# A change to a kernel

A Trainium2 kernel in raw Bass. Each change is traced through the code before it is run; then its result is given, and at the end why.

## The inputs

From the reference program:

~~~python
kernel_name = 'mk_gnn_preln_d2_gnn_r8_703ef8'
~~~

The reference program's inputs, by name, type and shape:

~~~text
x: float32 [6250, 256]
src: int32 [106250]
dst: int32 [106250]
edge_weight: float32 [106250]
L0_gnn_ln6_g: float32 [256]
L0_gnn_ln6_b: float32 [256]
L0_gnn_W6: float32 [256, 256]
L0_gnn_b6: float32 [256]
L0_gnn_ln7_g: float32 [256]
L0_gnn_ln7_b: float32 [256]
L0_gnn_W7: float32 [256, 256]
L0_gnn_b7: float32 [256]
L0_gnn_Wp: float32 [256, 256]
L0_gnn_bp: float32 [256]
L1_gnn_gat_W: float32 [256, 256]
L1_gnn_att_src: float32 [4, 64]
L1_gnn_att_dst: float32 [4, 64]
L1_gnn_gat_bias: float32 [256]
L1_gnn_prelu1_a: float32 [256]
L1_gnn_Wq: float32 [256, 256]
L1_gnn_bq: float32 [256]
L1_gnn_Wk: float32 [256, 256]
L1_gnn_bk: float32 [256]
L1_gnn_Wv: float32 [256, 256]
L1_gnn_bv: float32 [256]
L1_gnn_Wskip: float32 [256, 256]
L1_gnn_bskip: float32 [256]
L1_gnn_prelu2_a: float32 [256]
~~~

## The kernel

This version passes the check below. Parts that the changes do not touch are left out, as marked.

~~~python
from contextlib import ExitStack
import concourse.bass as bass
from concourse import mybir
F32 = mybir.dt.float32
I32 = mybir.dt.int32
I16 = mybir.dt.int16
ALU = mybir.AluOpType
ACT = mybir.ActivationFunctionType
P = 128
N = 6250
E = 106250
D = 256
H = 4
# ... lines 14 to 19 left out
NP = NT * P
NW = NP + P
ROW = 260
RW = D + 1
AGW = 264
# ... lines 25 to 51 left out
    both = eng.value_load(m.ctw[0:1, bass.ds(g * TW + TW - 1, 1)]) & TABLE_BITS
# ... lines 53 to 64 left out
def hold(m, eng):
    eng.sem_inc(m.held[str(eng.engine)], 1)
# ... lines 67 to 73 left out
def prepare(nc, m, a):
    TB = 4
    NTB = NGW // TB
    A = 8
# ... lines 78 to 82 left out
    with ExitStack() as c:
# ... lines 84 to 86 left out
        psW = c.enter_context(nc.psum_tensor("in_psW", [TB * A, 2, 512], F32))
# ... lines 88 to 122 left out
        rows = lambda t_: t_[0:NP, :].rearrange("(t p) n -> p t n", p=P)
# ... lines 124 to 129 left out
        def _(pool):
# ... lines 131 to 134 left out
            nc.gpsimd.memset(m.ident[:], 0.0).then_inc(s_set, 1)
            pool.wait_ge(s_set, 1)
            nc.gpsimd.affine_select(out=m.ident[:], in_=m.ident[:], compare_op=ALU.not_equal, fill=1.0,
# ... lines 138 to 150 left out
        def _(sp):
# ... lines 152 to 157 left out
            for k, n in enumerate(m.ROWS):
                sp.dma_start(m.rows[:, k, :], a[n].partition_broadcast(P)).then_inc(s_w, 16)
# ... lines 160 to 166 left out
            with nc.allow_non_contiguous_dma(reason="the blocks of a group's own rows and columns"):
# ... lines 168 to 187 left out
            for j in range(NLB):
# ... lines 189 to 192 left out
                sp.dma_start(rows(m.t1)[:, batch(j), :], h[:, batch(j), :]).then_inc(s_st, 16)
# ... lines 194 to 197 left out
        def _(dve):
# ... lines 199 to 213 left out
            y.chain(nc.vector.scalar_tensor_tensor(loF[:], hiF[:], -float(B), m.relW[:, 0:NC], ALU.mult, ALU.add))
            dve.wait_ge(s_set, 1)
            for t in range(NTB):
# ... lines 217 to 224 left out
                nc.vector.tensor_tensor(hi[:, t % 2], hi[:, t % 2], each(m.wF[:, 0:NC], A), ALU.mult).then_inc(s_hi, 1)
# ... lines 226 to 247 left out
            y.chain(nc.vector.scalar_tensor_tensor(cw[:, :, 5], xbw[:], 64.0, nww[:], ALU.mult, ALU.add))
            nc.vector.tensor_scalar(m.steps[:], m.iota[:, 0:NT], float(P), None, ALU.mult)
            nc.vector.memset(m.rcolW[:, NGW:NGW + 1], 0.0)
# ... lines 251 to 287 left out
            def factors(j, part_, s_sd, s_nm):
                dve.wait_ge(s_sd, j + 1)
                y.chain(nc.vector.reciprocal(r[:, part_], sd[:, part_]))
                nc.vector.scalar_tensor_tensor(nm[:, part_], mv[:, part_, :, 0], -1.0, r[:, part_], ALU.mult, ALU.mult).then_inc(s_nm, 1)
# ... lines 292 to 295 left out
            def affine(j):
                dve.wait_ge(s_nrm2, j + 1)
                y.chain(nc.vector.tensor_tensor(h[:, batch(j), :], h[:, batch(j), :],
                                                m.row("g6").unsqueeze(1).broadcast_to([P, LB, D]), ALU.mult))
# ... lines 300 to 322 left out
            nc.vector.tensor_tensor(disT[:], disT[:], posT[:], ALU.mult).then_inc(s_dis, 1)
# ... lines 324 to 327 left out
            for j in range(NLB):
                if j not in ON_ACT:
                    nc.vector.tensor_tensor(h[:, batch(j), :], h[:, batch(j), :],
                                            dis[:, batch(j)].unsqueeze(2).broadcast_to([P, LB, D]), ALU.mult).then_inc(s_scd, 1)
# ... lines 332 to 338 left out
            y.chain(nc.vector.tensor_scalar(m.mk01[:, :, 0, 1:UW], lastE[:, :, 0:UW - 1], -BIG, None, ALU.mult))
            y.chain(nc.vector.tensor_scalar(m.mk01[:, :, 1, 1:UW], lastE[:, :, 0:UW - 1][:, :, ::-1], -BIG, None, ALU.mult))
            for j, e in ((0, 0), (1, UW - 1)):
                y.chain(nc.vector.tensor_tensor(m.mkFL[:, :, j, :], rel, rel[:, :, e:e + 1].broadcast_to([P, NGW, UW]), ALU.not_equal))
            y.chain(nc.vector.tensor_scalar(m.mkFL[:], m.mkFL[:], -BIG, None, ALU.mult))
# ... lines 344 to 348 left out
            y.chain(nc.vector.tensor_tensor(mks[:, 0, 0:P], con[:], sgl[:], ALU.mult))
            y.chain(nc.vector.tensor_tensor(mks[:, 1, 0:P], nex[:], sgl[:], ALU.mult))
            y.chain(nc.vector.tensor_copy(mks[:, 2, 0:P], con[:]))
            nc.vector.tensor_scalar(mks[:], mks[:], -1.0, BIG, ALU.add, ALU.mult).then_inc(s_seg, 1)
            dve.wait_ge(s_rel2, 1)
            nc.vector.tensor_scalar(m.rcolW[:, 0:NGW], pt[:, 2, 0:NGW], m.iotap[:, 0:1], None, ALU.is_equal).then_inc(s_seg, 1)
# ... lines 355 to 361 left out
            for k in range(2):
                nc.vector.tensor_scalar(m.wqk[:, k, :], pt[:, 2 + k, 0:D + 1], float(D) ** -0.5, None, ALU.mult)
            dve.wait_ge(s_pw, 3)
            y.chain(nc.vector.tensor_scalar(m.bqk[:], pt[0:1, 1, 0:D + 1], float(D) ** -0.5, None, ALU.mult))
        @block.tensor
        def _(pe):
# ... lines 368 to 370 left out
            for t in range(NTB):
                pe.wait_ge(s_lo, t + 1)
                pe.wait_ge(s_hi, t + 1)
                to = psW[:, t // 8, t % 8 * TB * B:(t % 8 + 1) * TB * B]
# ... lines 375 to 381 left out
            for c_ in range(NCH):
                n_ = min(P, NC - c_ * P)
                to = psX[0:n_, c_ * P:c_ * P + P] if c_ < 4 else psD[0:n_, (c_ - 3) * P:(c_ - 2) * P]
                last = nc.tensor.transpose(to, m.relW[:, c_ * P:c_ * P + n_], m.ident[:])
# ... lines 386 to 412 left out
            nc.tensor.transpose(psD[:, 0:NT], disT[:], m.ident[0:NT, 0:NT]).then_inc(s_dT, 1)
# ... lines 414 to 423 left out
        def _(act):
            for j in range(NLB):
                act.dma_start(h[:, batch(j), :], rows(a["x"])[:, batch(j), :]).then_inc(s_x[j], 16)
            for k, (n0, n1) in enumerate(((0, 8), (8, NTB))):
                act.wait_ge(s_mm, n1)
                nc.scalar.activation(sums[:, n0:n1].rearrange("p t g b -> p (t g b)"),
                                     psW[:, k, 0:(n1 - n0) * TB * B], ACT.Copy).then_inc(s_sums, 1)
# ... lines 431 to 439 left out
            def first_half(j):
                normalise(j, 0, ACT.Relu, s_nm1, s_nrm1)
                act.wait_ge(s_nrm1, j + 1)
                act.dma_start(rows(m.h0)[:, batch(j), 0:D], h[:, batch(j), :]).then_inc(s_h0[j], 16)
# ... lines 444 to 463 left out
            with nc.allow_non_contiguous_dma(reason="a column of the records"):
                act.dma_start(rows(m.h0)[:, :, D], dis[:]).then_inc(s_col, 16)
# ... lines 466 to 471 left out
def gcn_layer(nc, m, tag, layer):
# ... lines 473 to 478 left out
    with ExitStack() as c:
        sb = lambda n, s, d=F32: c.enter_context(nc.sbuf_tensor(tag + n, s, d))
        sem = semaphores(nc, c, tag)
        psb = lambda n: c.enter_context(nc.psum_tensor(tag + n, [P, 512], F32))
        G = sb("G", [P, NBW, UW, D])
        oh, scol = sb("oh", [P, UW, P]), sb("scol", [P, 1])
# ... lines 485 to 494 left out
        (s_zero, s_oh, s_ohu, s_scol, s_agg, s_ev, s_done, s_own, s_add, s_chain, s_turn, s_lt, s_prod,
         s_hid, s_turn2, s_lt2, s_prod2, s_var, s_dev, s_rd, s_nrm, s_turn3, s_lt3, s_prod3, s_res, s_st) = (sem(n) for n in (
             "zero", "oh", "ohu", "scol", "agg", "ev", "done", "own", "add", "chain", "turn", "lt", "prod",
# ... lines 498 to 548 left out
        def _(dve):
            y = Tally(dve, s_chain)
            def spread(k, w, q):
                dve.wait_ge(s_ohu, w * UW + (q + 1) * QW)
                hold(m, dve)
                for u in range(q * QW, q * QW + QW):
                    nc.vector.tensor_scalar(oh[:, u, :], m.iota[:], relx[:, u:u + 1], wx[:, u:u + 1],
                                            ALU.is_equal, ALU.mult).then_inc(s_oh, 1)
            def node(n, between):
                dve.wait_ge(s_own, n * LD + LD)
                dve.wait_ge(s_ev, n + 1)
# ... lines 560 to 567 left out
                y.chain(nc.vector.scalar_tensor_tensor(o1, psO[:, 0:D], dis, bias, ALU.mult, ALU.add))
# ... lines 569 to 581 left out
                if layer == 1:
# ... lines 583 to 585 left out
                    y.chain(nc.vector.tensor_tensor(rd[:], rd[:], dis, ALU.mult))
                    y.chain(nc.vector.tensor_scalar(nb[:], src, mv[:, 0:1], rd[:, 0:1], ALU.subtract, ALU.mult))
                    y.chain(nc.vector.tensor_tensor(nb[:], nb[:], m.row("g7"), ALU.mult))
                    nc.vector.scalar_tensor_tensor(o2[:], m.row("c7"), dis, nb[:], ALU.mult, ALU.add).then_inc(s_res, 1)
# ... lines 590 to 596 left out
            with dve.Fori(0, NGW) as k:
                nwin, past = load_pack(nc, m, dve, k)
                base = past + k
                with dve.Fori(0, nwin) as i:
# ... lines 601 to 607 left out
                    def between():
                        nc.vector.tensor_tensor(scol[:], m.rcolW[:, bass.ds(k, 1)], m.first[:, bass.ds(i, 1)],
                                                ALU.mult).then_inc(s_scol, 1)
# ... lines 611 to 617 left out
        def _(pe):
            def turn(n, src, ready, done):
                pe.wait_ge(ready, n + 1)
                hold(m, pe)
                nc.tensor.transpose(psT[:, 0:P], src[:, 0:P], m.ident[:])
                nc.tensor.transpose(psT[:, P:2 * P], src[:, P:2 * P], m.ident[:]).then_inc(done, 1)
# ... lines 624 to 645 left out
            with pe.Fori(0, NGW // NBW) as t:
                for b in range(NBW):
                    nwin, past = load_pack(nc, m, pe, t * NBW + b)
                    base = past + (t * NBW + b)
                    with pe.Fori(0, nwin) as i:
                        w = base + i
                        for u in range(UW):
                            for j in between.get(u, ()):
                                step(w, j)
                            if u == 0:
                                pe.wait_ge(s_ev, w + 1)
                                hold(m, pe)
                            if u == UW - 1:
                                pe.wait_ge(s_scol, w + 1)
                                nc.tensor.matmul(ps[0:1, 0:D], scol[:], stage[:], start=False, stop=False)
                            if u % QW == 0:
                                pe.wait_ge(s_g[b][u // QW], t * (16 * QW) + 16 * QW)
                                pe.wait_ge(s_oh, w * UW + u + QW)
                            last = nc.tensor.matmul(ps[:, 0:D], oh[:, u, :], G[:, b, u, :], start=(u == 0), stop=(u == UW - 1))
                            if u % QW == QW - 1 and u < UW - 1:
                                last.then_inc(s_ohu, QW)
                        last.then_inc(s_ohu, QW)
                        for j in behind:
                            step(w, j)
            base, = load_wide(nc, m, pe, NGW, ("base",))
            for j in range(2 if layer == 1 else 6):
                step(base, j)
        @block.scalar
        def _(act):
            def evict(n, r, ready, done):
                act.wait_ge(ready, n + 1)
                hold(m, act)
                nc.scalar.activation(lt[:, r, :], psT[:, 0:D], ACT.Copy).then_inc(done, 1)
            def node(n):
                evict(n, 0, s_turn, s_lt)
                if layer == 2:
                    evict(n, 1, s_turn2, s_lt2)
                act.wait_ge(s_var, n + 1)
                hold(m, act)
                nc.scalar.activation(sd[:], mv[:, 1:2], ACT.Sqrt, bias=m.eps[:, 0:1]).then_inc(s_dev, 1)
                if layer == 2:
                    evict(n, 2, s_turn3, s_lt3)
            def result(n):
                act.wait_ge(s_rd, n + 1)
                act.wait_ge(s_st, n * ST + ST)
                act.wait_ge(s_prod3, n + 1)
                hold(m, act)
                nc.scalar.activation(t3[:], psG[:, 0:AGW], ACT.Copy, scale=rd[:, 0:1]).then_inc(s_res, 1)
            act.wait_ge(s_zero, 1)
            act.sem_inc(s_ev, 1)
            with act.Fori(0, NGW) as k:
                nwin, past = load_pack(nc, m, act, k)
                base = past + k
                with act.Fori(0, nwin) as i:
                    w = base + i
                    node(w)
                    act.wait_ge(s_ohu, (w + 2) * UW)
                    hold(m, act)
                    nc.scalar.activation(stage[:], ps[:, 0:D], ACT.Copy).then_inc(s_ev, 1)
                    if layer == 2:
                        result(w)
                act.sem_inc(s_done, 1)
            base, = load_wide(nc, m, act, NGW, ("base",))
            node(base)
            if layer == 2:
                result(base)
def gat_layer(nc, m):
    tag = "g3_"
    LD, ST, NQ = 16, 48, UW // QW
    GL = UW * 16
    SW = HC + 1
    with ExitStack() as c:
        sb = lambda n, s, d=F32: c.enter_context(nc.sbuf_tensor(tag + n, s, d))
        sem = semaphores(nc, c, tag)
        psb = lambda n, s: c.enter_context(nc.psum_tensor(tag + n, s, F32))
        G, Gp = sb("G", [P, NBW, UW, AGW]), sb("Gp", [P, 2, UW, AGW])
        oh, ohT = sb("oh", [P, 2, UW, P]), sb("ohT", [P, UW, P])
        relx, relz, scol, stage = sb("relx", [P, UW]), sb("relz", [P, UW]), sb("scol", [P, H]), sb("stage", [P, AGW])
        win, winx, mkr = sb("win", [P, 2, H]), sb("winx", [P, H]), sb("mkr", [H, 2, 3 * (P + 1)])
        relb = sb("relb", [P, 2, UW * P], I16)
        L, F, W, M, W2 = (sb(n, [P, H, UW]) for n in ("L", "F", "W", "M", "W2"))
        T, z, mkx = sb("T", [P, 2, H, UW]), sb("z", [P, H, UW + 1]), sb("mkx", [P, 2, H, UW])
        run, In, Lb, Out = sb("run", [H, P + 1]), sb("In", [H, P]), sb("Lb", [H, P + 1]), sb("Out", [H, P])
        pf, rec, e = sb("pf", [1, H]), sb("rec", [P, AGW]), sb("e", [P, 2, H])
        v, v2, t4, lt, q_ = sb("v", [P, D]), sb("v2", [P, D]), sb("t4r", [P, RW]), sb("lt", [P, 2, P]), sb("q", [P, RW])
        skip = sb("skip", [P, D])
        mx, ls, m2, ab, sm, rs = (sb(n, [P, H]) for n in ("mx", "ls", "m2", "ab", "sm", "rs"))
        psA, psP, ps, psN, psO, psR = (psb("psA", [P, 512]), psb("psP", [P, 512]), psb("ps", [P, 512]), psb("psN", [P, 512]),
                                       psb("psO", [P, 512]), psb("psR", [P, 512]))
        psW, psK = psb("psW", [P, 512]), psb("psK", [P, 512])
        psB = psR[:, 256:256 + 2 * H].rearrange("p (j h) -> p j h", j=2)
        psF = psR[:, 272:272 + H]
        p = psP[:, 0:H * UW].rearrange("p (h u) -> p h u", h=H)
        s_g = [sem(f"gath{b}") for b in range(NBW)]
        s_mk = [sem(f"mk{b}") for b in range(2)]
        s_win = [sem(f"win{b}") for b in range(2)]
        s_rb = [sem(f"rb{b}") for b in range(2)]
        (s_zero, s_relx, s_oh, s_hT, s_pa, s_aq, s_pw, s_agx, s_ev, s_scol, s_pf, s_mkx, s_L, s_F, s_s1, s_rt, s_run, s_Lb, s_In,
         s_s2, s_cpy, s_bt, s_edge, s_W2, s_M, s_z, s_exp, s_lastM, s_gp, s_xch, s_xoh, s_xpa, s_xpu, s_xwin, s_own,
         s_node, s_ex, s_exn, s_e, s_used, s_red, s_x1, s_turn, s_lt, s_prod, s_res, s_st) = (sem(n) for n in (
             "zero", "relx", "oh", "hT", "pa", "aq", "pw", "agx", "ev", "scol", "pf", "mkx", "L", "F", "s1", "rt", "run", "Lb", "In",
             "s2", "cpy", "bt", "edge", "W2", "M", "z", "exp", "lastM", "gp", "xch", "xoh", "xpa", "xpu", "xwin", "own",
             "node", "ex", "exn", "e", "used", "red", "x1", "turn", "lt", "prod", "res", "st"))
        block = c.enter_context(nc.Block())
        heads = lambda t_: t_.rearrange("p u (h c) -> p u h c", h=H)
        uh = lambda t_: t_.rearrange("p h u -> p u h")
        flat = lambda t_: t_.rearrange("p h u -> p (h u)")
        cols = lambda t_, k: t_[:, bass.ds(k * UW, UW)]
        KN = 9
        def passes(eng, body):
            body(0, 0, 0, 0, None)
            with nc.Fori(0, (NGW - 1) // NLOOP, engines=bass.OrderedEngineSet([eng.engine]), hint_back_edge=True) as t:
                past = None
                for j in range(1, NLOOP + 1):
                    past = body(t * NLOOP + j, t * (NLOOP // NBW) + j // NBW, t * (NLOOP // 2) + j // 2, j % NBW, past)
            past = None
            for k in range((NGW - 1) // NLOOP * NLOOP + 1, NGW + 1):
                past = body(k, k // NBW, k // 2, k % NBW, past)
        def parts(k):
            if not isinstance(k, int):
                return True, True, True
            return k < NGW, k >= 1, k + 1 < NGW
        @block.gpsimd
        def _(pool):
            nc.gpsimd.memset(run[:], -BIG)
            nc.gpsimd.memset(Lb[:], -BIG)
            nc.gpsimd.memset(t4[:], 1.0)
            nc.gpsimd.memset(stage[:], 0.0).then_inc(s_zero, 1)
            for g in range(NGW):
                b = g % NBW
                if g >= NBW:
                    pool.wait_ge(s_gp, (g - NBW + 1) * NQ)
                for u in range(UW):
                    pool.indirect_dma_start(G[:, b, u, :], None, m.t3, IOA(ap=m.srcI[:, g * UW + u:g * UW + u + 1],
                                                                           axis=0)).then_inc(s_g[b], 16)
        @block.sync
        def _(sp):
            def load(start):
                sp.dma_start(rec[:], m.t3[bass.ds(start, P), :]).then_inc(s_own, 16)
            def store(n, start):
                sp.wait_ge(s_res, n + 1)
                sp.wait_ge(s_st, n * ST + ST)
                hold(m, sp)
                sp.dma_start(m.t4[bass.ds(start, P), :], t4[:]).then_inc(s_st, 16)
                sp.dma_start(m.qk[bass.ds(start, P), :], q_[:]).then_inc(s_st, 16)
                sp.dma_start(m.sk[bass.ds(start, P), :], skip[:]).then_inc(s_st, 16)
            def turn(n, start, before):
                sp.wait_ge(s_used, n + 1)
                hold(m, sp)
                load(start)
                store(n, before)
            def places(k, b):
                sp.dma_start(relb[:, b % 2, :], m.relrow[bass.ds(k * (UW * P), UW * P)].partition_broadcast(P)).then_inc(s_rb[b % 2], 16)
            def window(k, r):
                d0, = load_wide(nc, m, sp, k, ("d0",))
                sp.dma_start(win[:, r, :], m.t3[bass.ds(d0, P), ROW:AGW]).then_inc(s_win[r], 16)
            def row_masks(k, r):
                sp.dma_start(mkr[:, r, :], m.rmask[bass.ds(k * (3 * (P + 1)), 3 * (P + 1))].partition_broadcast(H)).then_inc(s_mk[r], 16)
            def body(k, kq, kh, b, past):
                logits, agg, lead = parts(k)
                if lead:
                    if agg:
                        sp.wait_ge(s_s2, k)
                        hold(m, sp)
                    row_masks(k + 1, (b + 1) % 2)
                if not isinstance(k, int) or k + 2 < NGW:
                    sp.wait_ge(s_pa, k + 1)
                    hold(m, sp)
                    window(k + 2, b % 2)
                if logits:
                    d0, = load_wide(nc, m, sp, k, ("d0",))
                    nwin, xb = load_pack(nc, m, sp, k)
# ... lines 818 to 847 left out
        def _(dve):
# ... lines 849 to 876 left out
            def node_maxima(n):
                y.at(n * KN)
                dve.wait_ge(s_own, n * LD + LD)
                dve.wait_ge(s_ev, n + 1)
# ... lines 881 to 884 left out
                y.chain(nc.vector.tensor_scalar(mx[:], sums[:, :, HC], 0.0, -BIG, ALU.is_equal, ALU.mult))
                y.k += 1
                nc.vector.scalar_tensor_tensor(ls[:], ls[:], 0.2, ls[:], ALU.mult, ALU.max).then_inc(s_node, 1)
                y.chain(nc.vector.tensor_tensor(mx[:], mx[:], stage[:, ROW:AGW], ALU.add))
                y.chain(nc.vector.tensor_tensor(m2[:], mx[:], ls[:], ALU.max))
                nc.vector.tensor_tensor(e[:, 0], mx[:], m2[:], ALU.subtract)
                nc.vector.tensor_tensor(e[:, 1], ls[:], m2[:], ALU.subtract).then_inc(s_ex, 1)
            def node_factors(n):
                y.at(n * KN + 5)
                sums = hv(stage[:, 0:ROW])
                dve.wait_ge(s_exn, n + 1)
                hold(m, dve)
                y.chain(nc.vector.tensor_tensor(ab[:], sums[:, :, HC], e[:, 0], ALU.mult))
                y.chain(nc.vector.scalar_tensor_tensor(sm[:], ab[:], 1e-16, e[:, 1], ALU.add, ALU.add))
                y.chain(nc.vector.reciprocal(rs[:], sm[:]))
                nc.vector.tensor_tensor(e[:], e[:], rs[:].unsqueeze(1).broadcast_to([P, 2, H]), ALU.mult).then_inc(s_e, 1)
            def node_rows(n):
                y.at(n * KN + 8)
                sums = hv(stage[:, 0:ROW])
                dve.wait_ge(s_e, n + 1)
                dve.wait_ge(s_used, n + 1)
                hold(m, dve)
                for h in range(H):
                    last = nc.vector.scalar_tensor_tensor(v[:, h * HC:h * HC + HC], sums[:, h, 0:HC], e[:, 0, h:h + 1],
                                                          v2[:, h * HC:h * HC + HC], ALU.mult, ALU.add)
                last.then_inc(s_red, 1)
                dve.wait_ge(s_red, n + 1)
                hold(m, dve)
                y.chain(nc.vector.tensor_tensor(v[:], v[:], m.row("gat_bias"), ALU.add))
            def node_prelu(n):
                dve.wait_ge(s_st, n * ST + ST)
                hold(m, dve)
                nc.vector.scalar_tensor_tensor(t4[:, 0:D], v[:], 0.0, m.row("prelu1"), ALU.min, ALU.mult).then_inc(s_x1, 1)
                dve.wait_ge(s_x1, n * 2 + 1)
                hold(m, dve)
                nc.vector.scalar_tensor_tensor(t4[:, 0:D], v[:], 0.0, t4[:, 0:D], ALU.max, ALU.add).then_inc(s_x1, 1)
            def node_all(n):
                node_maxima(n)
                node_factors(n)
                node_rows(n)
                node_prelu(n)
            def logits_more(k, b, nwin, xb, xb1):
                hold(m, dve)
                with dve.If(nwin > 1):
                    with dve.Fori(1, nwin) as i:
                        dve.wait_ge(s_agx, xb1 + 1)
                        hold(m, dve)
                        extra_turned(b, i, xb + xb1 + i - 1)
                        dve.wait_ge(s_xpa, xb + i + 1)
                        hold(m, dve)
                        nc.vector.tensor_tensor(uh(L[:]), uh(L[:]), psA[:, 0:H * UW].rearrange("p (u h) -> p u h", h=H),
                                                ALU.add).then_inc(s_xpu, 1)
                        dve.wait_ge(s_xpu, xb + i)
                        hold(m, dve)
            def aggregate_more(k, nwin, xb, filled, scored):
                hold(m, dve)
                with dve.If(nwin > 1):
                    with dve.Fori(1, nwin) as i:
                        dve.wait_ge(s_agx, xb + i)
                        dve.wait_ge(s_pa, scored)
                        hold(m, dve)
                        extra_hot(k, i, filled + i - 1, xb + i - 1)
                        node_all(xb + k + i)
                        hold(m, dve)
            def weigh(b, q):
                us = slice(q * QW, q * QW + QW)
                part = lambda t_: heads(t_[:, :, 0:ROW])[:, us, :, 0:HC]
                nc.vector.tensor_tensor(part(Gp[:, b % 2]), part(G[:, b]), uh(p)[:, us].unsqueeze(3).broadcast_to([P, QW, H, HC]),
                                        ALU.mult).then_inc(s_gp, 1)
            def body(k, kq, kh, b, past):
                logits, agg, lead = parts(k)
                r = b % 2
                nwin, xb = load_pack(nc, m, dve, k)
                nwin1, xb1, n1 = 1, 0, 0
                if agg:
                    nwin1, xb1 = past or load_pack(nc, m, dve, k - 1)
                    n1 = xb1 + (k - 1)
                if logits:
                    dve.wait_ge(s_g[b], kq * GL + GL)
                    dve.wait_ge(s_pa, k + 1)
# ... lines 965 to 975 stand in the diff
                    nc.vector.scalar_tensor_tensor(L[:], L[:], 0.2, L[:], ALU.mult, ALU.max).then_inc(s_L, 1)
                if lead:
                    dve.wait_ge(s_oh, k * NQ + NQ)
                    hold(m, dve)
                    nc.vector.tensor_copy(relx[:], cols(m.relW, k + 1)).then_inc(s_relx, 1)
                if logits:
                    dve.wait_ge(s_mkx, k + 1)
                    dve.wait_ge(s_L, k * 2 + 2)
                    hold(m, dve)
                    nc.vector.tensor_tensor_scan(flat(F[:]), flat(mkx[:, 0]), flat(L[:]), -BIG, ALU.add, ALU.max).then_inc(s_F, 1)
                    dve.wait_ge(s_F, k + 1)
                    hold(m, dve)
                    nc.vector.tensor_tensor_scan(flat(W[:])[:, ::-1], flat(mkx[:, 1]), flat(F[:])[:, ::-1], -BIG,
                                                 ALU.add, ALU.max).then_inc(s_s1, 1)
                if agg:
                    node_maxima(n1)
                if lead:
                    if agg:
                        dve.wait_ge(s_agx, xb1 + 1)
# ... lines 995 to 1000 stand in the diff
                    hold(m, dve)
                    nc.vector.tensor_tensor_scan(run[:, 1:P + 1], mkr[:, r, 0:128], psR[0:H, P:2 * P], run[:, 0:1],
                                                 ALU.add, ALU.max).then_inc(s_run, 1)
                    nc.vector.tensor_tensor_scan(Lb[:, 0:P][:, ::-1], mkr[:, r, 129:257][:, ::-1], psR[0:H, 0:P][:, ::-1], -BIG,
                                                 ALU.add, ALU.max).then_inc(s_Lb, 1)
                    dve.wait_ge(s_run, k + 1)
                    hold(m, dve)
                    nc.vector.tensor_tensor(In[:], run[:, 0:P], mkr[:, r, 258:386], ALU.add).then_inc(s_In, 1)
                    dve.wait_ge(s_Lb, k + 1)
                    hold(m, dve)
                    nc.vector.tensor_tensor(Out[:], Lb[:, 1:P + 1], mkr[:, r, 259:387], ALU.add).then_inc(s_s2, 1)
                    dve.wait_ge(s_In, k + 1)
                    hold(m, dve)
                    nc.vector.tensor_copy(run[:, 0:1], run[:, P:P + 1]).then_inc(s_cpy, 1)
                if agg:
                    node_factors(n1)
                if lead:
                    dve.wait_ge(s_relx, k + 2)
                    for q in range(NQ):
                        one_hot(k + 1, b + 1, q)
                if logits:
                    dve.wait_ge(s_bt, k + 1)
                    hold(m, dve)
                    edge = m.mkFL[:, bass.ds(k, 1)].rearrange("p a j u -> p (a j) u")
                    nc.vector.tensor_tensor(T[:], edge.unsqueeze(2).broadcast_to([P, 2, H, UW]),
                                            psB.unsqueeze(3).broadcast_to([P, 2, H, UW]), ALU.add).then_inc(s_edge, 1)
                    dve.wait_ge(s_edge, k + 1)
                    if agg:
                        dve.wait_ge(s_lastM, k)
                    hold(m, dve)
                    nc.vector.tensor_tensor(W2[:], T[:, 0], W[:], ALU.max).then_inc(s_W2, 1)
                    dve.wait_ge(s_W2, k + 1)
                    hold(m, dve)
                    nc.vector.tensor_tensor(M[:], W2[:], T[:, 1], ALU.max).then_inc(s_M, 1)
                    dve.wait_ge(s_M, k + 1)
                    dve.wait_ge(s_cpy, k + 1)
                    hold(m, dve)
                    nc.vector.tensor_tensor(z[:, :, 0:UW], L[:], M[:], ALU.subtract)
                    nc.vector.tensor_tensor(z[:, :, UW], psB[:, 0], M[:, :, 0], ALU.subtract).then_inc(s_z, 1)
                if agg:
                    node_rows(n1)
                    node_prelu(n1)
                    aggregate_more(k - 1, nwin1, xb1, xb + nwin - 1 + xb1, k + 2 if lead else NGW)
                if logits:
                    if not (isinstance(k, int) and k < 2):
                        dve.wait_ge(s_aq, (k - 1) * NQ)
                    if agg:
                        dve.wait_ge(s_agx, xb1 + 1)
                    hold(m, dve)
                    nc.vector.tensor_tensor(Gp[:, r, :, ROW:AGW], uh(M[:]),
                                            cols(m.lastE, k).unsqueeze(2).broadcast_to([P, UW, H]), ALU.mult).then_inc(s_lastM, 1)
                    dve.wait_ge(s_exp, k + 1)
                    hold(m, dve)
                    for q in range(NQ):
                        weigh(b, q)
                return nwin, xb
            dve.wait_ge(s_zero, 1)
            dve.sem_inc(s_agx, 1)
            nc.vector.tensor_copy(relx[:], m.relW[:, 0:UW]).then_inc(s_relx, 1)
            dve.wait_ge(s_relx, 1)
            for q in range(NQ):
                turned_hot(0, 16, q)
            for q in range(NQ):
                one_hot(0, 0, q)
            passes(dve, body)
            base, = load_wide(nc, m, dve, NGW, ("base",))
            node_all(base)
        @block.tensor
        def _(pe):
            def score(k, kh, b, q):
                if q == 0:
                    pe.wait_ge(s_win[b % 2], kh * 16 + 16)
                pe.wait_ge(s_hT, k * NQ + q + 1)
                hold(m, pe)
                for u in range(q * QW, q * QW + QW):
                    last = nc.tensor.matmul(psA[:, u * H:u * H + H], ohT[:, u, :], win[:, b % 2, :], start=True, stop=True)
                if q == NQ - 1:
                    last.then_inc(s_pa, 1)
            def node_turn(n):
                pe.wait_ge(s_x1, n * 2 + 2)
                hold(m, pe)
                for j in range(2):
                    last = nc.tensor.transpose(psN[:, j * P:j * P + P], t4[:, j * P:j * P + P], m.ident[:])
                last.then_inc(s_turn, 1)
                nc.tensor.matmul(psW[:], m.ident[:], m.rows[:, 0:2, :], start=True, stop=True)
            def node_multiply(n):
                pe.wait_ge(s_lt, n + 1)
                hold(m, pe)
                for j in range(2):
                    nc.tensor.matmul(psO[:, 0:RW], lt[:, j, :], m.wqk[:, j, :], start=(j == 0), stop=False)
                nc.tensor.matmul(psO[:, 0:RW], m.ones[0:1, :], m.bqk[:], start=False, stop=True)
                for j in range(2):
                    nc.tensor.matmul(psK[:, 0:D], lt[:, j, :], m.wsk[:, j, :], start=(j == 0), stop=False)
                nc.tensor.matmul(psK[:, 0:D], m.ones[0:1, :], m.bsk[:], start=False, stop=True).then_inc(s_prod, 1)
            def body(k, kq, kh, b, past):
                logits, agg, lead = parts(k)
                b1 = (b - 1) % 2
                nwin1, xb1, n1 = 1, 0, 0
                if agg:
                    nwin1, xb1 = past or load_pack(nc, m, pe, k - 1)
                    n1 = xb1 + (k - 1)
                def add(q):
                    if q == 0:
                        pe.wait_ge(s_ev, n1 + 1)
                        pe.wait_ge(s_pw, k)
                    pe.wait_ge(s_gp, (k - 1) * NQ + q + 1)
                    hold(m, pe)
                    for u in range(q * QW, q * QW + QW):
                        if u == UW - 1:
                            pe.wait_ge(s_scol, k)
                            for h in range(H):
                                nc.tensor.matmul(ps[0:1, h * SW:h * SW + SW], scol[:, h:h + 1], stage[:, h * SW:h * SW + SW],
                                                 start=False, stop=False)
                        last = nc.tensor.matmul(ps[:, 0:AGW], oh[:, b1, u, :], Gp[:, b1, u, :], start=(u == 0), stop=(u == UW - 1))
                    last.then_inc(s_aq, 1)
                if agg:
# ... lines 1117 to 1123 stand in the diff
                        with pe.Fori(1, nwin) as i:
                            e0 = xb + i - 1
                            pe.wait_ge(s_xoh, xb + xb1 + i)
                            hold(m, pe)
                            pe.wait_ge(s_xwin, e0 * 16 + 16)
                            hold(m, pe)
                            for u in range(UW):
                                last = nc.tensor.matmul(psA[:, u * H:u * H + H], ohT[:, u, :], winx[:], start=True, stop=True)
                            last.then_inc(s_xpa, 1)
                if agg:
                    add(0)
                if logits:
                    pe.wait_ge(s_s1, k + 1)
                    hold(m, pe)
                    nc.tensor.transpose(psR[0:H, 0:P], W[:, :, 0], m.ident[:])
                    nc.tensor.transpose(psR[0:H, P:2 * P], W[:, :, UW - 1], m.ident[:]).then_inc(s_rt, 1)
                if agg:
                    for q in range(1, NQ):
                        add(q)
                if logits:
                    pe.wait_ge(s_s2, k + 1)
                    hold(m, pe)
                    nc.tensor.transpose(psB[:, 0], In[:], m.ident[0:H, 0:H])
                    nc.tensor.transpose(psB[:, 1], Out[:], m.ident[0:H, 0:H]).then_inc(s_bt, 1)
                if lead:
# ... lines 1149 to 1155 stand in the diff
                if agg:
                    with pe.If(nwin1 > 1):
                        with pe.Fori(1, nwin1) as i:
                            pe.wait_ge(s_ev, n1 + i + 1)
                            pe.wait_ge(s_xoh, xb + nwin - 1 + xb1 + i)
                            hold(m, pe)
                            for u in range(UW):
                                last = nc.tensor.matmul(ps[:, 0:AGW], ohT[:, u, :], Gp[:, b1, u, :], start=(u == 0), stop=(u == UW - 1))
                            last.then_inc(s_agx, 1)
                            node_turn(n1 + i)
                            node_multiply(n1 + i)
                return nwin, xb
            for q in range(NQ):
                score(0, 0, 0, q)
            passes(pe, body)
            base, = load_wide(nc, m, pe, NGW, ("base",))
            node_turn(base)
            node_multiply(base)
        @block.scalar
        def _(act):
            def node_exp(n):
                act.wait_ge(s_ex, n + 1)
                hold(m, act)
                nc.scalar.activation(e[:], e[:], ACT.Exp).then_inc(s_exn, 1)
            def node_own(n):
                act.wait_ge(s_e, n + 1)
                hold(m, act)
                for h in range(H):
                    last = nc.scalar.activation(v2[:, h * HC:h * HC + HC], rec[:, h * SW:h * SW + HC], ACT.Copy, scale=e[:, 1, h:h + 1])
                last.then_inc(s_used, 1)
            def node_evict(n):
                act.wait_ge(s_turn, n + 1)
                hold(m, act)
                nc.scalar.activation(lt[:].rearrange("p j e -> p (j e)"), psN[:, 0:D], ACT.Copy).then_inc(s_lt, 1)
            def node_result(n):
                act.wait_ge(s_st, n * ST + ST)
                act.wait_ge(s_prod, n + 1)
                hold(m, act)
                nc.scalar.activation(q_[:], psO[:, 0:RW], ACT.Copy)
                nc.scalar.activation(skip[:], psK[:, 0:D], ACT.Copy).then_inc(s_res, 1)
            def finish(n):
                act.wait_ge(s_red, n + 1)
                hold(m, act)
                nc.scalar.activation(stage[:], ps[:, 0:AGW], ACT.Copy).then_inc(s_ev, 1)
            def masks(k):
                nc.scalar.activation(mkx[:], m.mk01[:, bass.ds(k, 1)].rearrange("p a j u -> p (a j) u")
                                     .unsqueeze(2).broadcast_to([P, 2, H, UW]), ACT.Copy).then_inc(s_mkx, 1)
            def body(k, kq, kh, b, past):
                logits, agg, lead = parts(k)
                nwin1, xb1, n1 = 1, 0, 0
                if agg:
                    nwin1, xb1 = past or load_pack(nc, m, act, k - 1)
                    n1 = xb1 + (k - 1)
                nwin, xb = load_pack(nc, m, act, k)
                if agg:
                    node_exp(n1)
                if lead:
                    act.wait_ge(s_s1, k + 1)
                    hold(m, act)
                    masks(k + 1)
                if agg:
                    node_own(n1)
                if logits:
                    act.wait_ge(s_z, k + 1)
                    if agg:
                        act.wait_ge(s_pf, k)
                    hold(m, act)
                    nc.scalar.activation(p, z[:, :, 0:UW], ACT.Exp)
                    nc.scalar.activation(pf[:], z[0:1, :, UW], ACT.Exp).then_inc(s_exp, 1)
                    if not (isinstance(k, int) and k < 2):
                        act.wait_ge(s_aq, (k - 1) * NQ)
                    if agg:
                        act.wait_ge(s_agx, xb1 + 1)
                    hold(m, act)
                    nc.scalar.activation(heads(Gp[:, b % 2, :, 0:ROW])[:, :, :, HC], uh(z[:, :, 0:UW]), ACT.Exp).then_inc(s_pw, 1)
                if agg:
                    act.wait_ge(s_aq, k * NQ)
                    finish(n1)
                if agg:
                    node_evict(n1)
                    node_result(n1)
                    with act.If(nwin1 > 1):
                        with act.Fori(1, nwin1) as i:
                            node_exp(n1 + i)
                            node_own(n1 + i)
                            act.wait_ge(s_agx, xb1 + i + 1)
                            hold(m, act)
                            finish(n1 + i)
                            node_evict(n1 + i)
                            node_result(n1 + i)
                return nwin, xb
            act.wait_ge(s_zero, 1)
            act.sem_inc(s_ev, 1)
# ... lines 1249 to 1255 left out
def transformer_layer(nc, m):
# ... lines 1257 to 1259 left out
    with ExitStack() as c:
        sb = lambda n, s, d=F32: c.enter_context(nc.sbuf_tensor(tag + n, s, d))
        sem = semaphores(nc, c, tag)
        psb = lambda n, s: c.enter_context(nc.psum_tensor(tag + n, s, F32))
        G = sb("G", [P, NBW, UW, RW])
        oh, ohT, ohx = sb("oh", [P, 4, UW, P]), sb("ohT", [P, UW, P]), sb("ohx", [P, UW, P])
        relx, relz, scol, stage = sb("relx", [P, 2, UW]), sb("relz", [P, UW]), sb("scol", [P, 2]), sb("stage", [P, RW])
# ... lines 1267 to 1275 left out
        psA, ps, psN, psO, psR = (psb("psA", [P, 2, 512]), psb("ps", [P, 2, 512]), psb("psN", [P, 512]),
                                   psb("psO", [P, 512]), psb("psR", [P, 512]))
        psB, psF = psR[:, 256:258], psR[:, 272:273]
# ... lines 1279 to 1282 left out
        (s_zero, s_relx, s_oh, s_hT, s_pa, s_pu, s_aq, s_ok, s_agx, s_ev, s_scol, s_pf, s_F, s_s1, s_rt, s_run, s_Lb, s_In,
         s_s2, s_cpy, s_bt, s_edge, s_W2, s_M, s_z, s_exp, s_gp, s_xch, s_xoh, s_xop, s_xpa, s_xpu, s_xwin, s_own,
         s_sum, s_x1, s_base, s_turn, s_lt, s_prod, s_out, s_res, s_st) = (sem(n) for n in (
             "zero", "relx", "oh", "hT", "pa", "pu", "aq", "ok", "agx", "ev", "scol", "pf", "F", "s1", "rt", "run", "Lb", "In",
# ... lines 1287 to 1383 left out
        def _(dve):
# ... lines 1385 to 1405 left out
            def dot(b, u, into, counter):
                nc.vector.tensor_tensor_reduce(out=junk[:, u % 2, :], in0=G[:, b, u, :], in1=psA[:, u % 2, 0:RW], scale=1.0, scalar=0.0,
                                               op0=ALU.mult, op1=ALU.add, accum_out=into[:, u:u + 1]).then_inc(counter, 1)
            def node_sum(n):
                dve.wait_ge(s_ev, n + 1)
# ... lines 1411 to 1416 left out
            def node_scale(n):
                dve.wait_ge(s_sum, n * 2 + 2)
                hold(m, dve)
                nc.vector.tensor_scalar(an[:], stage[:], rs[:, 0:1], None, ALU.mult).then_inc(s_x1, 1)
            def node_base(n):
# ... lines 1422 to 1424 left out
                nc.vector.scalar_tensor_tensor(base_[:], m.row("bv"), an[:, D:RW], skip[:], ALU.mult, ALU.add).then_inc(s_base, 1)
# ... lines 1426 to 1430 left out
            def node_halves(n):
# ... lines 1432 to 1435 left out
                nc.vector.scalar_tensor_tensor(v[:], v[:], 0.0, m.row("prelu2"), ALU.min, ALU.mult).then_inc(s_out, 1)
# ... lines 1437 to 1475 left out
            def row_forward(k, r, kh):
# ... lines 1477 to 1481 left out
                nc.vector.tensor_tensor_scan(run[:, 1:P + 1], mkr[:, r, 0:128], psR[0:1, P:2 * P], run[:, 0:1],
                                             ALU.add, ALU.max).then_inc(s_run, 1)
            def row_backward(r):
                nc.vector.tensor_tensor_scan(Lb[:, 0:P][:, ::-1], mkr[:, r, 129:257][:, ::-1], psR[0:1, 0:P][:, ::-1], -BIG,
# ... lines 1486 to 1515 left out
            def carry_column(k, r):
                dve.wait_ge(s_pf, k + 1)
                hold(m, dve)
                nc.vector.tensor_scalar(scol[:, r:r + 1], psF, m.rcolW[:, bass.ds(k, 1)], None, ALU.mult).then_inc(s_scol, 1)
# ... lines 1520 to 1609 left out
        def _(pe):
            def node_turn(n):
                pe.wait_ge(s_x1, n + 1)
                hold(m, pe)
                for j in range(2):
                    last = nc.tensor.transpose(psN[:, j * P:j * P + P], an[:, j * P:j * P + P], m.ident[:])
# ... lines 1616 to 1622 left out
            def body(k, kq, kh, b, past):
# ... lines 1624 to 1636 left out
                def add(u):
                    if u % QW == 0:
                        pe.wait_ge(s_gp, (k - 2) * NQ + u // QW + 1)
                    if u == UW - 1:
                        pe.wait_ge(s_ev, n2 + 1)
                        hold(m, pe)
                        pe.wait_ge(s_scol, k - 1)
                        nc.tensor.matmul(ps[0:1, r, 0:RW], scol[:, b % 2:b % 2 + 1], stage[:], start=False, stop=False)
# ... lines 1645 to 1647 left out
                def row_turn():
                    pe.wait_ge(s_s1, k)
                    hold(m, pe)
                    nc.tensor.transpose(psR[0:1, 0:P], W[:, 0:1], m.ident[:])
                    nc.tensor.transpose(psR[0:1, P:2 * P], W[:, UW - 1:UW], m.ident[:]).then_inc(s_rt, 1)
                def row_back():
                    pe.wait_ge(s_s2, k)
                    hold(m, pe)
                    nc.tensor.transpose(psB[:, 0:1], In[:], m.ident[0:1, 0:1])
                    nc.tensor.transpose(psB[:, 1:2], Out[:], m.ident[0:1, 0:1]).then_inc(s_bt, 1)
                def carry_factor():
                    pe.wait_ge(s_exp, k)
                    hold(m, pe)
                    nc.tensor.matmul(psF, m.ones[0:1, :], p[0:1, r1, UW:UW + 1], start=True, stop=True).then_inc(s_pf, 1)
# ... lines 1662 to 1696 left out
                if agg:
                    with pe.If(nwin2 > 1):
                        with pe.Fori(1, nwin2) as i:
                            node_turn(n2 + i)
                            node_multiply(n2 + i)
                            pe.wait_ge(s_ev, n2 + i + 1)
# ... lines 1703 to 1716 left out
        def _(act):
            def node(n):
                act.wait_ge(s_turn, n + 1)
                hold(m, act)
                nc.scalar.activation(lt[:].rearrange("p j e -> p (j e)"), psN[:, 0:D], ACT.Copy).then_inc(s_lt, 1)
            def finish(n, r):
                act.wait_ge(s_x1, n + 1)
                hold(m, act)
                nc.scalar.activation(stage[:], ps[:, r, 0:RW], ACT.Copy).then_inc(s_ev, 1)
# ... lines 1726 to 1731 left out
            def body(k, kq, kh, b, past):
# ... lines 1733 to 1741 left out
                if chain:
                    act.wait_ge(s_z, k)
                    if not (isinstance(k, int) and k < 3):
                        act.wait_ge(s_pf, k - 2)
# ... lines 1746 to 1769 left out
            act.sem_inc(s_ev, 1)
# ... lines 1771 to 1773 left out
def build(nc, a, out):
    with ExitStack() as c:
# ... lines 1776 to 1778 left out
        m.ident, m.ones, m.iota = sb("ident", [P, P]), sb("ones", [P, P]), sb("iota", [P, P])
# ... lines 1780 to 1782 left out
        m.steps, m.rcolW = sb("steps", [P, NT]), sb("rcolW", [P, NGW + 1])
# ... lines 1784 to 1786 left out
        m.rows = sb("rows", [P, len(m.ROWS), D])
        m.row = lambda n: m.rows[:, m.ROWS.index(n), :]
# ... lines 1789 to 1821 left out
    after = per(dst[2:], UW - 1).copy()
# ... lines 1823 to 1844 left out
~~~

## The check

Each version is built for the chip and then run in the instruction-level simulator with its race detector on. The run must end, and the outputs must be finite and agree with the reference within bounds. A version can fail by a data race, a semaphore race, a deadlock, NaN or inf, wrong values, a read of memory that it has not written, or a refusal by the build. The simulator fills memory that was never written with NaN and refuses most reads of bytes that still belong to an earlier tile.

## Change 1, to the kernel above

~~~diff
--- before.py
+++ after.py
@@ -965,11 +965,6 @@
                     hold(m, dve)
                     nc.vector.tensor_tensor(uh(L[:]), heads(G[:, b, :, 0:ROW])[:, :, :, HC],
                                             psA[:, 0:H * UW].rearrange("p (u h) -> p u h", h=H), ALU.add).then_inc(s_L, 1)
-                if agg:
-                    dve.wait_ge(s_pf, k)
-                    dve.wait_ge(s_ev, n1 + 1)
-                    hold(m, dve)
-                    nc.vector.tensor_scalar(scol[:], psF, m.rcolW[:, bass.ds(k - 1, 1)], None, ALU.mult).then_inc(s_scol, 1)
                 if logits:
                     dve.wait_ge(s_L, k * 2 + 1)
                     logits_more(k, b, nwin, xb, xb1)
@@ -995,6 +990,11 @@
                         hold(m, dve)
                     for q in range(NQ):
                         turned_hot(b + 1, (kh + b % 2) * 16 + 16, q)
+                if agg:
+                    dve.wait_ge(s_pf, k)
+                    dve.wait_ge(s_ev, n1 + 1)
+                    hold(m, dve)
+                    nc.vector.tensor_scalar(scol[:], psF, m.rcolW[:, bass.ds(k - 1, 1)], None, ALU.mult).then_inc(s_scol, 1)
                 if logits:
                     dve.wait_ge(s_mk[r], kh * 16 + 16)
                     dve.wait_ge(s_rt, k + 1)
@@ -1117,7 +1117,6 @@
                     pe.wait_ge(s_exp, k)
                     hold(m, pe)
                     nc.tensor.matmul(psF, m.ones[0:1, :], pf[:], start=True, stop=True).then_inc(s_pf, 1)
-                    nc.tensor.matmul(psW[:], m.ident[:], m.rows[:, 0:2, :], start=True, stop=True)
                 nwin, xb = load_pack(nc, m, pe, k)
                 if logits:
                     with pe.If(nwin > 1):
@@ -1149,7 +1148,8 @@
                     for q in range(NQ):
                         score(k + 1, kh + (b % 2), b + 1, q)
                 if logits:
-                    nc.tensor.matmul(psW[:], m.ident[:], m.rows[:, 0:2, :], start=True, stop=True)
+                    for j in range(2):
+                        nc.tensor.matmul(psW[:], m.ident[:], m.rows[:, 0:2, :], start=True, stop=True)
                 if agg:
                     node_turn(n1)
                     node_multiply(n1)
~~~

### Trace

1. Hunks in order.
 - Hunk 1 (DVE `body` in `gat_layer`) removes the `if agg` block: waits on `s_pf >= k` and `s_ev >= n1 + 1`, a `tensor_scalar` from `psF` and `m.rcolW` into `scol`, and an increment of `s_scol`.
 - Hunk 2 puts the same block after the `turned_hot` loop, before `dve.wait_ge(s_rt, k + 1)`.
 - Hunk 3 (PE) drops one filler matmul into `psW`.
 - Hunk 4 (PE) makes the later filler matmul run twice into `psW`.

2. Fillers. `psW` is a bank of its own (`psb("psW", [P, 512])`). The operands `m.ident` and `m.rows[:, 0:2, :]` are the same as before, and N is 2*256 = 512, exactly one bank. The printed GAT lines have no reader of `psW`. Both copies use start=True on the same engine, so nothing accumulates. The neighbours are `score(k + 1)` in `psA` and the transposes of `node_turn` in `psN`, which are different banks. These hunks affect only timing.

3. Does the later `scol` starve the PE? In body k=1 the PE issues `psF` with `s_pf` = 1, then `add(0)`, the two row transposes (`s_rt` = 2), then the remaining adds. The one containing u = UW-1 waits for `s_scol >= 1`. The DVE reaches the new place after the logits, both scans, `node_maxima(n1)` and `turned_hot`. Its visible waits there are `s_mkx >= 2`, `s_own`, `s_ev` and `s_agx >= xb1 + 1`. None needs the last add of body 1. `s_rt` is waited on after the block, and the PE raises it before the last add if NQ > 1. The internals of `turned_hot` are left out, so its own waits are not visible. No cycle shows in the printed lines. The same order repeats at a middle k. At k = NGW both logits and lead are False, so the block simply follows `node_maxima`.

4. Is `scol` overwritten while the PE still reads it? The carry matmul of body k-1 is covered by ACT's `finish`, which waits for `s_aq` and then raises `s_ev`. The DVE still waits for `s_ev >= n1 + 1`. The initial `sem_inc(s_ev, 1)` covers n1 = 0. That wait moved with its block, so this write is ordered. The next `psF` write needs `s_exp >= k + 1`, reached through `s_z`, which the DVE issues after the moved read. That closes overwriting of the `psF` bytes.

5. What else shares the bank of `psF`? `psF = psR[:, 272:272 + H]`, `psB` is `psR[:, 256:264]`, and the row transposes write `psR[0:H, 0:P]` and `psR[0:H, P:2 * P]`. All are in one 2 KiB bank. The transposes write partitions 0..3 and `psF` is read on partitions 0..127, so quadrant 0 is common. The Trainium skill's PSUM page states that two different engines in one bank and quadrant at once collide even at disjoint columns, so disjoint bytes do not help.

6. What ordered them before? The PE row transposes follow `pe.wait_ge(s_s1, k + 1)`. In the old body the DVE read `psF`, raised `s_scol`, and only later ran the backward scan that raises `s_s1`. The later scan's completion thus stood between the read and the transposes.

7. What orders them now, at k=1? The DVE raises `s_s1` to 2, runs `node_maxima(0)`, runs `turned_hot`, then reads `psF` after `s_pf >= 1`, already met. The PE has written `psF`, done `add(0)`, and is released by `s_s1 >= 2`. It writes `psR[0:H, 0:256]`. Does `add(0)` hold it? Its waits are `s_ev`, `s_pw` and `s_gp`; `s_scol` belongs to u = UW-1 only. UW and QW are left out, but `for q in range(1, NQ): add(q)` and the split of adds around the transposes indicate NQ > 1, so `add(0)` does not reach that u. With NQ = 1 it would close the gap.

8. Does the DVE wait for the transposes before its read? `dve.wait_ge(s_rt, k + 1)` comes after the moved block. `s_pf >= k` covers the earlier `psF` matmul, not the row transposes after it. So neither side waits for the other: PE writes and a DVE read of `psR`, quadrant 0, are unordered in each body with both logits and agg, k = 1 to NGW-1.

9. Could values fail instead? The transposes do not touch columns 272..275, and all waits for data remain. On an uncolliding schedule the numbers are unchanged, so the fault is one of ordering only.

10. Weighing: fillers are harmless, `scol` reuse is closed by `s_ev`, and no deadlock shows. The bank conflict on `psR` between the row transposes and the moved `psF` read arises first at k = 1. The forecast is a data race of the PSUM-bank kind; the remaining doubt is whether the detector sees bank sharing without byte overlap on this schedule.

Verdict before the run: it fails with a data race (chance of passing: 17 in 100).

### Result

The version failed with a data race.

~~~text
PsumBankConflict: PSUM bank conflict (core 0): DVE READ(g3_psR) and the earlier PE WRITE(g3_psR) both use PSUM bank 5, partitions 0-31, and nothing orders them: the earlier instruction is PE instruction #2889 and engine DVE is only synchronized with PE instructions through #2883.
Prior Instruction I-18068 :  PE Matmult out=[dt.float32@g3_psR_set+128:[[512, 4], [1, 128]]] in=[dt.float32@ident_set:[[128, 128], [1, 128]], dt.float32@g3_W_set+15:[[64, 128], [16, 4]]] start_tensor_calc=True stop_tensor_calc=True is_transpose=True tile_size=(128, 32) tile_position=(0, 0)  update:S[g3_rt]++1
Current Instruction I-13707 : DVE TensorScalarPtr out=[dt.float32@g3_scol_set:[[4, 128], [1, 4]]] in=[dt.float32@g3_psR_set+272:[[512, 128], [1, 4]], dt.float32@rcolW_set:R[DVE_tmp_13710][[53, 128], [1, 1]]] op0=AluOpType.mult reverse0=False op1=AluOpType.bypass reverse1=False apply_transpose=False is_tensor_scalar_addr=False is_scalar_tensor_tensor=False is_tensor_tensor_scan=False negate_second_output=False  update:S[g3_scol]++1
~~~

## Trying a fix

Step 8 of the trace found this: the PE write to g3_psR+128, which raises g3_rt, and the DVE read at g3_psR+272 into g3_scol are unordered on bank 5, partitions 0-31. The moved read has to wait for s_rt >= k + 1 whenever the body has logits.

~~~diff
--- before.py
+++ after.py
@@ -993,4 +993,6 @@
                 if agg:
                     dve.wait_ge(s_pf, k)
+                    if logits:
+                        dve.wait_ge(s_rt, k + 1)
                     dve.wait_ge(s_ev, n1 + 1)
                     hold(m, dve)
~~~

The transposes now finish before the psF read, and the next psR writes wait for s_s2, which the DVE raises afterwards. The new wait could deadlock only if add(0) needed scol; the split of adds makes NQ > 1 likely, and s_s1 is already raised. At k = NGW no transposes exist and the wait is skipped. A second ordering fault in left-out lines is the remaining risk. Chance of passing: 90 in 100.

The patched version passed the check.

The run confirms that the added `s_rt` wait brings no deadlock and no second fault, but not how a chip behaves, since the patched version was not run on one. The wait cures the fault and keeps every hunk. It gives up any run of the `psF` read ahead of the row transposes. In bodies with logits, the block could instead follow the existing `s_rt` wait. "At k = NGW no transposes exist" is false: `node_turn(n1)` still transposes into `psN`; what is absent is every transpose into `psR`, the row transposes and the two into `psB` alike. NQ > 1 was a guess at left-out lines.

## Why change 1 failed

The deciding rule is in the Trainium skill's PSUM page: two engines must not use one bank and 32-partition quadrant at once, even at disjoint columns. Before the change, the `psF` read stood ahead of the scan that raises `s_s1`, for which the row transposes wait. By that page a chip would be harmed when the accesses overlap in time: it raises PSUM_COLLISION and mostly returns wrong data to a colliding read.

The trace in hindsight. The forecast was right. Steps 5 to 8 decided it, and they hold.

Step 3 is false in its list: "Its visible waits there are `s_mkx >= 2`, `s_own`, `s_ev` and `s_agx >= xb1 + 1`". The path also prints waits on `s_g[b]`, `s_pa`, `s_oh`, `s_L` and `s_F`, on `s_xpa` and `s_xpu` in `logits_more` where `nwin > 1`, and the moved block adds `s_pf`. The omission did not affect the finding. Step 4 misplaces a wait: `finish` itself waits for `s_red`, and it is ACT's `body` that waits for `s_aq` before it calls `finish`. Its conclusion on `scol` stands.

Step 7 rested on left-out UW and QW and inferred NQ > 1; its "already met" for `s_pf` was assumed. Step 3 also rested on the unseen `turned_hot`. The first result settles the closing doubt: the detector reports bank sharing without byte overlap. The patched version passed, so its longer wait closes no cycle with `add(0)` or with the last add, which waits for `s_scol`.

To carry over. When a PSUM read moves past the instruction whose semaphore releases another engine, list every tensor view in that bank and check that each other engine's access in a shared quadrant is still ordered with the read, even at disjoint columns.
